# A change to a kernel

A Trainium2 kernel in Tile for eight cores. Each change is traced through the code before it is run; then its result is given, and at the end why.

## The inputs

From the reference program:

~~~python
kernel_name = 'mk_flamingo_gated_d1_seqx_r4_1efb4c'
~~~

The reference program's inputs, by name, type and shape, before any split over the cores:

~~~text
x: bfloat16 [8, 256, 512]
ctx_512: bfloat16 [8, 256, 128]
g_xattn: bfloat16 [1]
g_ffn: bfloat16 [1]
L0_xattn_q_norm_w: bfloat16 [512]
L0_xattn_k_norm_w: bfloat16 [128]
L0_xattn_w_out: bfloat16 [512, 512]
L0_ffn_A: bfloat16 [64, 16, 512]
L0_ffn_B: bfloat16 [64, 512, 16]
L0_ffn_W: bfloat16 [512, 512]
L0_ffn_bias: bfloat16 [512]
~~~

## The kernel

This version passes the check below.

~~~python
import contextlib
import math
import numpy as np
import ml_dtypes
import concourse.bass as bass
import concourse.tile as tile
from concourse import mybir
from concourse.libnrt import PhysicalAddress, get_dma_mask_from_physical, logical_to_physical_core_id
BF = mybir.dt.bfloat16
F16 = mybir.dt.float16
F32 = mybir.dt.float32
ALU = mybir.AluOpType
ACTF = mybir.ActivationFunctionType
ENG = mybir.EngineType
T = 256
C = 512
NT = 2
HD = 32
EPS = 1e-5
def input_shard_spec():
    ax = ("core_a", "core_b", "hbm")
    return {"x": (ax, None, None), "ctx_512": (ax, None, None)}
def _consts():
    inv = 1.0 / 10000.0 ** (np.arange(0, HD, 2, dtype=np.float32) / HD)
    fr = np.outer(np.arange(T, dtype=np.float32), inv)
    emb = np.concatenate([fr, fr], -1)
    cos, sin = np.cos(emb), np.sin(emb)
    sgn = np.concatenate([-np.ones(16), np.ones(16)])
    sin = sin * sgn[None]
    cos = cos.reshape(NT, 128, HD).transpose(1, 0, 2).reshape(128, NT * HD)
    sin = sin.reshape(NT, 128, HD).transpose(1, 0, 2).reshape(128, NT * HD)
    p = np.arange(128)
    ident = np.eye(128)
    bd = (p[:, None] // 64 == p[None, :] // 64) / 16.0
    ff = (p[:, None] % 64 == np.arange(64)[None, :]) * 1.0
    cm = (p[None, :] >= p[:, None]) * 1.0
    parts = dict(cm=cm, cos=cos, sin=sin, ident=ident, bd=bd, ff=ff)
    off, o = {}, 0
    for k, v in parts.items():
        off[k] = (o, v.shape[1])
        o += v.shape[1]
    arr = np.concatenate(list(parts.values()), 1).astype(ml_dtypes.bfloat16)
    return arr, off
def kernel(tc, ins, outs):
    nc = tc.nc
    x, ctx = ins["x"], ins["ctx_512"]
    wo_d, A_d, B_d, W_d = (ins[k][:] for k in ("L0_xattn_w_out", "L0_ffn_A", "L0_ffn_B", "L0_ffn_W"))
    out = outs[0][:]
    carr, coff = _consts()
    cdram = nc.inline_tensor(carr)
    with contextlib.ExitStack() as st:
        sb = st.enter_context(tc.sbuf_pool(name="sb", bufs=1))
        wk = st.enter_context(tc.sbuf_pool(name="wk", bufs=2))
        big = st.enter_context(tc.psum_pool(name="big", bufs=2))
        one = st.enter_context(tc.psum_pool(name="one", bufs=4))
        x_sb = sb.tile([128, NT, C], BF, name="x_sb")
        cst = sb.tile([128, carr.shape[1]], BF, name="cst")
        ctx_sb = sb.tile([128, NT, 128], BF, name="ctx_sb")
        qw = sb.tile([128, C], BF, name="qw")
        kw = sb.tile([128, 128], BF, name="kw")
        g2 = sb.tile([128, 2], BF, name="g2")
        bias_b = sb.tile([128, C], BF, name="bias_b")
        w_sb = sb.tile([128, 4, C], BF, name="w_sb")
        wo_sb = sb.tile([128, 4, C], BF, name="wo_sb")
        A_sb = sb.tile([128, 8, C], BF, name="A_sb")
        B_sb = sb.tile([128, 8200], BF, name="B_sb")
        mine = [sb.tile([128, C], BF, name=f"mine{t}") for t in range(NT)]
        recv = [sb.tile([128, 8, n], BF, name=f"recv{i}") for i, n in enumerate((512, 256, 256))]
        outv = out.rearrange("r (t p) c -> p r t c", p=128)
        xv = x[0].rearrange("(t p) c -> p t c", p=128)
        nc.sync.dma_start(out=x_sb[:, 0], in_=xv[:, 0])
        nc.scalar.dma_start(out=cst[:], in_=cdram[:, :])
        nc.sync.dma_start(out=ctx_sb[:], in_=ctx[0].rearrange("(t p) c -> p t c", p=128))
        nc.scalar.dma_start(out=kw[:], in_=ins["L0_xattn_k_norm_w"][:].partition_broadcast(128))
        nc.sync.dma_start(out=qw[:], in_=ins["L0_xattn_q_norm_w"][:].partition_broadcast(128))
        nc.sync.dma_start(out=x_sb[:, 1], in_=xv[:, 1])
        nc.scalar.dma_start(out=g2[:, 0:1], in_=ins["g_xattn"][:].partition_broadcast(128))
        nc.scalar.dma_start(out=g2[:, 1:2], in_=ins["g_ffn"][:].partition_broadcast(128))
        nc.sync.dma_start(out=wo_sb[:], in_=wo_d.rearrange("(a p) e -> p a e", p=128))
        Av = A_d.rearrange("a (rh r8) h -> rh a r8 h", rh=2)
        nc.sync.dma_start(out=A_sb[0:64], in_=Av[0])
        nc.sync.dma_start(out=A_sb[64:128], in_=Av[1])
        nc.sync.dma_start(out=w_sb[:], in_=W_d.rearrange("(a p) e -> p a e", p=128))
        nc.sync.dma_start(out=bias_b[:], in_=ins["L0_ffn_bias"][:].partition_broadcast(128))
        Bv = B_d.rearrange("a j r -> a (j r)")
        nc.sync.dma_start(out=B_sb[0:64, 8:8200], in_=Bv)
        nc.sync.dma_start(out=B_sb[64:128, 0:8192], in_=Bv)
        def cc(name):
            o, n = coff[name]
            return cst[:, o : o + n]
        ident, bd, ff = cc("ident"), cc("bd"), cc("ff")
        cosv = cc("cos").rearrange("p (t d) -> p t d", t=NT)
        sinv = cc("sin").rearrange("p (t d) -> p t d", t=NT)
        nc.scalar.preload_act_table_set("exp_and_others")
        zz = sb.tile([128, 512], BF, name="zz")
        nc.vector.memset(zz[:], 0.0)
        npw = sb.tile([128, 3], F32, name="npw")
        nc.gpsimd.memset(npw[:, 0:2], -0.5)
        nc.gpsimd.memset(npw[:, 2:3], -1.0)
        id16 = sb.tile([128, 128], F16, name="id16")
        krz = sb.tile([128, NT, 4, 128], BF, name="krz")
        vau = sb.tile([128, NT, 4, 34], BF, name="vau")
        nc.gpsimd.memset(krz[:], 0.0)
        nc.gpsimd.memset(vau[:, :, :, 32:34], 1.0)
        ssq = sb.tile([128, NT], F32, name="ssq")
        junk = sb.tile([128, 128], BF, name="junk")
        rk = sb.tile([128, NT], F32, name="rk")
        SC = 1.0 / math.sqrt(HD)
        def warm(n):
            ps = one.tile([128, 512], F32, name="tp")
            for _ in range(n):
                nc.tensor.matmul(ps[:], zz[:, 0:128], zz[:], start=True, stop=True)
        def flat(ap):
            n = len(ap.shape)
            return ap if n == 2 else ap.rearrange("p a b -> p (a b)") if n == 3 else ap.rearrange("p a b c -> p (a b c)")
        def power(dst, src, a, b):
            nc.gpsimd.tensor_scalar(dst, src, a, b, ALU.mult, ALU.add)
            nc.gpsimd.tensor_tensor(dst, dst, npw[:, 0 : dst.shape[1]], ALU.pow)
        def rot(dst, src, sn, nh):
            v = lambda a: a.rearrange("p h (s d) -> p h s d", s=2)
            for s in range(2):
                nc.vector.tensor_tensor(
                    v(dst)[:, :, s, :], v(src)[:, :, 1 - s, :], sn[:, s * 16 : s * 16 + 16].unsqueeze(1).broadcast_to([128, nh, 16]), ALU.mult
                )
        kn = sb.tile([128, NT, 4, 32], BF, name="kn")
        k1 = sb.tile([128, NT, 4, 32], BF, name="k1")
        k2 = sb.tile([128, NT, 4, 32], BF, name="k2")
        kTz = sb.tile([128, NT, 4, 128], BF, name="kTz")
        def k_path():
            nc.vector.tensor_tensor(
                kn[:].rearrange("p t a b -> p t (a b)"), ctx_sb[:], kw[:].unsqueeze(1).broadcast_to([128, NT, 128]), ALU.mult
            )
            nc.vector.tensor_tensor(k1[:], kn[:], cosv.unsqueeze(2).broadcast_to([128, NT, 4, HD]), ALU.mult)
            v = lambda a: a[:].rearrange("p t c (s d) -> p t c s d", s=2)
            for s in range(2):
                nc.vector.tensor_tensor(
                    v(k2)[:, :, :, s, :],
                    v(kn)[:, :, :, 1 - s, :],
                    sinv[:, :, s * 16 : s * 16 + 16].unsqueeze(2).broadcast_to([128, NT, 4, 16]),
                    ALU.mult,
                )
            for t in range(NT):
                kout = krz[:, t].rearrange("p a b -> p (a b)").rearrange("p (x d) -> p x d", d=32)[:, 0:16:5, :]
                nc.vector.tensor_tensor(kout, k1[:, t], k2[:, t], ALU.add)
        def k_T():
            ps = one.tile([128, 1024], BF, name="tp")
            for t in range(NT):
                for c in range(4):
                    nc.tensor.transpose(ps[:, (t * 4 + c) * 128 : (t * 4 + c) * 128 + 128], krz[:, t, c, :], ident)
            for t in range(NT):
                nc.scalar.copy(kTz[:, t].rearrange("p a b -> p (a b)"), ps[:, t * 512 : t * 512 + 512])
        qT = sb.tile([128, NT, 4, 128], BF, name="qT")
        qr_ = {}
        st_ = {}
        def q_stats(t):
            st6 = wk.tile([128, 6], F32, name="st6")
            mv_ = wk.tile([128, 2], F32, name="mv_")
            r = wk.tile([128, 1], F32, name="r")
            nc.vector.bn_stats(st6[:], x_sb[:, t, :])
            nc.vector.bn_aggr(mv_[:], st6[:])
            power(r[:], mv_[:, 1:2], 1.0 + EPS, EPS * EPS)
            st_[t] = dict(mv_=mv_, r=r)
        def q_scales(t):
            d = st_[t]
            rr = wk.tile([128, 1], F32, name="rr")
            er = wk.tile([128, 1], F32, name="er")
            nc.gpsimd.tensor_scalar(rr[:], d["r"][:], 16.0, None, ALU.min)
            nc.gpsimd.tensor_scalar(er[:], rr[:], rr[:], EPS, ALU.mult, ALU.mult)
            d.update(rr=rr, er=er)
        def q_norm(t):
            d = st_[t]
            q = wk.tile([128, 16, HD], BF, name="q")
            f = q[:].rearrange("p h d -> p (h d)")
            if t == 0:
                nc.vector.tensor_scalar(f, x_sb[:, t, :], d["mv_"][:, 0:1], d["r"][:], ALU.subtract, ALU.mult)
            else:
                mr = wk.tile([128, 1], F32, name="mr")
                nc.gpsimd.tensor_scalar(mr[:], d["mv_"][:, 0:1], d["r"][:], -1.0, ALU.mult, ALU.mult)
                nc.scalar.activation(f, x_sb[:, t, :], ACTF.Identity, scale=d["r"][:], bias=mr[:])
            d["q"] = q
        def q_rope(t):
            q = st_[t]["q"]
            qn = wk.tile([128, 16, HD], BF, name="qn")
            q1 = wk.tile([128, 16, HD], BF, name="q1")
            q2 = wk.tile([128, 16, HD], BF, name="q2")
            qr = wk.tile([128, C], BF, name="qr")
            f = lambda a: a[:].rearrange("p h d -> p (h d)")
            nc.vector.tensor_tensor(f(qn), f(q), qw[:], ALU.mult)
            nc.vector.tensor_tensor(q1[:], qn[:], cosv[:, t, :].unsqueeze(1).broadcast_to([128, 16, HD]), ALU.mult)
            rot(q2[:], qn[:], sinv[:, t], 16)
            vin = lambda a: a[:].rearrange("p (c n) d -> p c n d", c=4)
            vout = qr[:].rearrange("p (n c d) -> p c n d", c=4, n=4)
            nc.vector.tensor_tensor(vout, vin(q1), vin(q2), ALU.add)
            qr_[t] = qr
        def q_T(t):
            ps = one.tile([128, 1024], BF, name="tp")
            for n in range(4):
                nc.tensor.transpose(ps[:, n * 128 : n * 128 + 128], qr_[t][:, n * 128 : n * 128 + 128], ident)
            nc.scalar.copy(qT[:, t].rearrange("p n q -> p (n q)"), ps[:, 0:512])
        tg = sb.tile([128, 2], F32, name="tg")
        def tanh_g(i):
            s = tg[:, i : i + 1]
            nc.scalar.activation(s, g2[:, i : i + 1], ACTF.Exp, scale=2.0)
            nc.gpsimd.tensor_scalar(s, s, 1.0, None, ALU.add)
            nc.gpsimd.tensor_tensor(s, s, npw[:, 2:3], ALU.pow)
            nc.gpsimd.tensor_scalar(s, s, -2.0, 1.0, ALU.mult, ALU.add)
        woT = sb.tile([128, 4, C], BF, name="woT")
        AT = sb.tile([128, 4, 8, 128], BF, name="AT")
        WT = sb.tile([128, 4, C], BF, name="WT")
        tgb = sb.tile([128, C], F32, name="tgb")
        def tr_sq(src, k2, evac):
            ps = one.tile([128, 1024], BF, name="tp")
            for k in range(2):
                for jc in range(4):
                    nc.tensor.transpose(
                        ps[:, k * 512 + jc * 128 : k * 512 + jc * 128 + 128], src[:, jc, (k2 * 2 + k) * 128 : (k2 * 2 + k) * 128 + 128], ident
                    )
            evac(ps)
        def wo_T(k2):
            def evac(ps):
                dst = woT[:, k2 * 2 : k2 * 2 + 2, :].rearrange("p a b -> p (a b)")
                if False:
                    nc.scalar.activation(dst, ps[:], ACTF.Copy, scale=tg[:, 0:1])
                else:
                    nc.vector.tensor_scalar(dst, ps[:], tg[:, 0:1], None, ALU.mult)
            tr_sq(wo_sb, k2, evac)
        def W_T(k2):
            tr_sq(w_sb, k2, lambda ps: nc.vector.tensor_copy(WT[:, k2 * 2 : k2 * 2 + 2, :].rearrange("p a b -> p (a b)"), ps[:]))
        def A_T(hc, eng):
            ps = one.tile([128, 1024], BF, name="tp")
            for r8 in range(8):
                nc.tensor.transpose(ps[:, r8 * 128 : r8 * 128 + 128], A_sb[:, r8, hc * 128 : hc * 128 + 128], ident)
            dst = AT[:, hc].rearrange("p a b -> p (a b)")
            if eng == "v":
                nc.vector.tensor_copy(dst, ps[:])
            else:
                nc.scalar.copy(dst, ps[:])
        PT = sb.tile([128, 3, 4, 4, 128], BF, name="PT")
        def S_pair(t, kt, cp):
            u = t + kt
            ps = big.tile([128, 2, 512], F32, name="big")
            for k in range(2):
                c = cp * 2 + k
                nc.tensor.matmul(ps[:, k], kTz[:, kt, c, :], qT[:, t, :, :], start=True, stop=True)
            dst = PT[:, u, cp * 2 : cp * 2 + 2]
            nc.scalar.activation(dst.rearrange("p a n q -> p (a n q)"), flat(ps[:]), ACTF.Exp, scale=rk[:, kt : kt + 1])
            if kt == t:
                nc.vector.tensor_tensor(PT[:, u, cp * 2 + 1], PT[:, u, cp * 2 + 1], cc("cm").unsqueeze(1).broadcast_to([128, 4, 128]), ALU.mult)
                for k in range(1):
                    d = PT[:, u, cp * 2 + k]
                    nc.gpsimd.affine_select(d, d, [[0, 4], [1, 128]], ALU.is_ge, 0.0, base=0, channel_multiplier=-1)
        X_ = {}
        def PV(t):
            pso = [one.tile([128, 8, 64], F32, name="tp") for _ in range(2)]
            for h in range(16):
                c, n = divmod(h, 4)
                for kt in range(t + 1):
                    nc.tensor.matmul(
                        pso[h // 8][:, h % 8, 0:33], PT[:, t + kt, c, n, :], vau[:, kt, c, 0:33], start=kt == 0, stop=kt == t, skip_group_check=True
                    )
            O = wk.tile([128, 16, HD], BF, name="O")
            rs = wk.tile([128, 16, 1], F32, name="rs")
            for b in range(2):
                nc.vector.reciprocal(rs[:, b * 8 : b * 8 + 8], pso[b][:, :, 32:33])
                nc.vector.tensor_tensor(
                    O[:, b * 8 : b * 8 + 8, :], pso[b][:, :, 0:32], rs[:, b * 8 : b * 8 + 8].broadcast_to([128, 8, HD]), ALU.mult
                )
            ps = one.tile([128, 1024], BF, name="tp")
            for i in range(4):
                nc.tensor.transpose(ps[:, i * 128 : i * 128 + 128], O[:, i * 4 : i * 4 + 4, :].rearrange("p h d -> p (h d)"), ident)
            OT = wk.tile([128, 4, 128], BF, name="OT")
            nc.vector.tensor_copy(flat(OT[:]), ps[:, 0:512])
            X_[t] = dict(OT=OT)
        def outproj(t):
            d = X_[t]
            psX = one.tile([128, 512], F32, name="tp")
            for i in range(4):
                nc.tensor.matmul(psX[:], d["OT"][:, i, :], woT[:, i, :], start=i == 0, stop=i == 3)
            x2 = wk.tile([128, C], F32, name="x2")
            s2 = wk.tile([128, 1], F32, name="s2")
            nc.vector.scalar_tensor_tensor(x2[:], psX[:], 1.0, x_sb[:, t, :], ALU.mult, ALU.add, accum_out=s2[:])
            s2r = wk.tile([128, 1], F32, name="s2r")
            rr = st_[t]["rr"]
            nc.vector.tensor_scalar(s2r[:], s2[:], rr[:], 1.0 / 512, ALU.mult, ALU.mult)
            xc = wk.tile([128, C], F16, name="xc")
            nc.vector.tensor_scalar(xc[:], x2[:], rr[:], s2r[:], ALU.mult, ALU.subtract)
            x2b = wk.tile([128, C], F32, name="x2b")
            if t == 0:
                nc.gpsimd.tensor_scalar(tgb[:], bias_b[:], tg[:, 1:2], None, ALU.mult)
            nc.gpsimd.tensor_tensor(x2b[:], x2[:], tgb[:], ALU.add)
            ps = one.tile([128, 1024], F16, name="tp")
            for hc in range(4):
                nc.tensor.transpose(ps[:, hc * 128 : hc * 128 + 128], xc[:, hc * 128 : hc * 128 + 128], id16[:])
            xT = wk.tile([128, 4, 128], F16, name="xT")
            nc.vector.tensor_copy(flat(xT[:]), ps[:, 0:512])
            d.update(x2b=x2b, xT=xT, xc=xc)
        def r2_path(t):
            d = X_[t]
            r2 = wk.tile([128, 1], F32, name="r2")
            junk2 = wk.tile([128, C], BF, name="junk2")
            nc.scalar.activation(junk2[:], d["xc"][:], ACTF.Square, accum_out=r2[:])
            power(r2[:], r2[:], 1.0 / 512, st_[t]["er"][:])
            nc.gpsimd.tensor_tensor(r2[:], r2[:], tg[:, 1:2], ALU.mult)
            d["r2"] = r2
        def vecs(t):
            d = X_[t]
            psV = big.tile([128, 8, 128], F32, name="big")
            sq = wk.tile([128, 8, 128], BF, name="sq")
            vb = wk.tile([128, 8, 128], BF, name="vb")
            for r8 in range(8):
                for hc in range(4):
                    nc.tensor.matmul(psV[:, r8, :], AT[:, hc, r8, :], d["xT"][:, hc, :], start=hc == 0, stop=hc == 3, skip_group_check=True)
                if r8 % 4 == 3:
                    g = slice(r8 - 3, r8 + 1)
                    nc.scalar.activation(flat(sq[:, g]), flat(psV[:, g]), ACTF.Square)
            nc.scalar.copy(flat(vb[:]), flat(psV[:]))
            d.update(sq=sq, vb=vb)
        def route(t):
            d = X_[t]
            psN = one.tile([128, 64], F32, name="tp")
            for r8 in range(8):
                nc.tensor.matmul(psN[:], d["sq"][:, r8, :], ff, start=r8 == 0, stop=r8 == 7)
            top = wk.tile([128, 8], F32, name="top")
            nc.vector.max(top[:], psN[:])
            mask = wk.tile([128, 2, 64], BF, name="mask")
            nc.vector.tensor_scalar(mask[:], psN[:].unsqueeze(1).broadcast_to([128, 2, 64]), top[:, 3:4], None, ALU.is_ge)
            psM = one.tile([128, 128], BF, name="tp")
            nc.tensor.transpose(psM[:], mask[:].rearrange("p a b -> p (a b)"), ident)
            mE = wk.tile([128, 128], BF, name="mE")
            nc.vector.tensor_copy(mE[:], psM[:])
            d["mE"] = mE
            mv = wk.tile([128, 8, 128], BF, name="mv")
            for k in range(2):
                g = slice(k * 4, k * 4 + 4)
                nc.vector.tensor_tensor(mv[:, g], d["vb"][:, g], mE[:].unsqueeze(1).broadcast_to([128, 4, 128]), ALU.mult)
            d["mv"] = mv
        def base(t, halves):
            d = X_[t]
            d["psF"] = {}
            for h0, h1 in halves:
                psF = one.tile([128, 512], F32, name="tp")
                for hc in range(4):
                    nc.tensor.matmul(psF[:, h0:h1], d["xT"][:, hc, :], WT[:, hc, h0:h1], start=hc == 0, stop=False)
                d["psF"][h0] = psF
        Bs = B_sb[:, 8:8200].rearrange("p (j r) -> p j r", r=16)
        def expand(t):
            d = X_[t]
            psE = big.tile([128, 8, 128], F32, name="big")
            ub = wk.tile([128, 4, 128], BF, name="ub")
            u = wk.tile([128, 8, 128], BF, name="u")
            for k in range(2):
                g = slice(k * 4, k * 4 + 4)
                nc.tensor.matmul(psE[:, g, :], bd, d["mv"][:, g, :])
            nc.scalar.copy(flat(ub[:]), flat(psE[:, 4:8]))
            for k in range(2):
                g = slice(k * 4, k * 4 + 4)
                src = ub[:] if k else psE[:, g]
                nc.vector.tensor_tensor(u[:, g], src, d["mE"][:].unsqueeze(1).broadcast_to([128, 4, 128]), ALU.mult)
            d["u"] = u
        def delta(t, h0, h1):
            d = X_[t]
            for r8 in range(8):
                nc.tensor.matmul(d["psF"][h0][:, h0:h1], d["u"][:, r8, :], Bs[:, h0:h1, r8], start=False, stop=r8 == 7)
        def final(t, h0, h1):
            d = X_[t]
            nc.vector.scalar_tensor_tensor(mine[t][:, h0:h1], d["psF"][h0][:, h0:h1], d["r2"][:], d["x2b"][:, h0:h1], ALU.mult, ALU.add)
        def gather(col, sends, recvs):
            for arm in tc.SwitchCoreId([ENG.Pool, ENG.SP], n=128):
                rank = arm.logical % 8
                dst_phys = logical_to_physical_core_id(arm.logical - rank, arm.node_id_4, trn_type="TRN2")
                pa = PhysicalAddress.from_phys(dst_phys, node_id=arm.node_id_4)
                mask_ = get_dma_mask_from_physical(arm.pa.phys, dst_phys)
                if rank != 0:
                    eng = [e for e in range(16) if mask_ >> e & 1]
                    for s, t, h0, h1 in sends:
                        col.remote_dma(
                            recv[s][:, rank],
                            mine[t][:, h0:h1],
                            remote_sem=col.sems[s],
                            pid=pa.pnc,
                            routing_id=pa.rid,
                            dma_engine_mask=sum(1 << e for e in eng[:8]),
                        )
                else:
                    for s, t, h0, h1 in sends:
                        col.wait_entry_barrier(synchronizes=[recv[s][:]])
                        nc.sync.dma_start(out=outv[:, 0, t, h0:h1], in_=mine[t][:, h0:h1])
                    for s, t, h0, h1 in recvs:
                        col.wait_inc(col.sems[s], 7 * 8, acquire=[recv[s][:]])
                        nc.sync.dma_start(out=outv[:, 1:8, t, h0:h1], in_=recv[s][:, 1:8])
        pieces = [(0, 0, 0, 512), (1, 1, 0, 256), (2, 1, 256, 512)]
        with tc.collective(replica_groups=[list(range(8))], shared_outs=[r[:] for r in recv], sems=3) as col:
            warm(8)
            q_stats(0)
            k_path()
            nc.vector.tensor_copy(id16[:], ident)
            for t in range(NT):
                nc.scalar.activation(junk[:], ctx_sb[:, t, :], ACTF.Square, accum_out=ssq[:, t : t + 1])
            power(rk[:], ssq[:], 32.0 / 128, 32 * EPS)
            k_T()
            warm(3)
            q_norm(0)
            q_rope(0)
            q_stats(1)
            q_T(0)
            q_norm(1)
            S_pair(0, 0, 0)
            S_pair(0, 0, 1)
            q_rope(1)
            tanh_g(0)
            tanh_g(1)
            wo_T(0)
            for t in range(NT):
                nc.gpsimd.tensor_copy(vau[:, t, :, 0:32], ctx_sb[:, t, :].rearrange("p (c d) -> p c d", d=HD))
            q_T(1)
            wo_T(1)
            for t in range(NT):
                q_scales(t)
            A_T(0, "v")
            S_pair(1, 0, 0)
            PV(0)
            S_pair(1, 0, 1)
            A_T(1, "v")
            outproj(0)
            S_pair(1, 1, 0)
            A_T(2, "s")
            A_T(3, "v")
            S_pair(1, 1, 1)
            vecs(0)
            PV(1)
            W_T(0)
            r2_path(0)
            route(0)
            outproj(1)
            W_T(1)
            base(0, [(0, 512)])
            expand(0)
            vecs(1)
            delta(0, 0, 512)
            final(0, 0, 512)
            gather(col, pieces[:1], [])
            r2_path(1)
            base(1, [(0, 256), (256, 512)])
            route(1)
            expand(1)
            gather(col, [], pieces[:1])
            delta(1, 0, 256)
            final(1, 0, 256)
            gather(col, pieces[1:2], [])
            delta(1, 256, 512)
            final(1, 256, 512)
            gather(col, pieces[2:], pieces[1:])
~~~

## The check

Each version is built for the chip and then run in the instruction-level simulator with its race detector on. The run must end, and the outputs must be finite and agree with the reference within bounds. A version can fail by a data race, a semaphore race, a deadlock, NaN or inf, wrong values, a read of memory that it has not written, or a refusal by the build. The simulator fills memory that was never written with NaN and refuses most reads of bytes that still belong to an earlier tile. Tile gives a tile its slot at its first write; tiles of one tag take their slots in the order in which the code first writes them, while other ready work may be reordered; a deadlock over slots is found when the kernel is built.

## Change 1, to the kernel above

~~~diff
--- before.py
+++ after.py
@@ -17,6 +17,7 @@
 NT = 2
 HD = 32
 EPS = 1e-5
+LIMIT = 128
 def input_shard_spec():
     ax = ("core_a", "core_b", "hbm")
     return {"x": (ax, None, None), "ctx_512": (ax, None, None)}
@@ -94,9 +95,9 @@
         nc.scalar.preload_act_table_set("exp_and_others")
         zz = sb.tile([128, 512], BF, name="zz")
         nc.vector.memset(zz[:], 0.0)
-        npw = sb.tile([128, 3], F32, name="npw")
+        npw = sb.tile([128, 4], F32, name="npw")
         nc.gpsimd.memset(npw[:, 0:2], -0.5)
-        nc.gpsimd.memset(npw[:, 2:3], -1.0)
+        nc.gpsimd.memset(npw[:, 2:4], -1.0)
         id16 = sb.tile([128, 128], F16, name="id16")
         krz = sb.tile([128, NT, 4, 128], BF, name="krz")
         vau = sb.tile([128, NT, 4, 34], BF, name="vau")
@@ -105,7 +106,6 @@
         ssq = sb.tile([128, NT], F32, name="ssq")
         junk = sb.tile([128, 128], BF, name="junk")
         rk = sb.tile([128, NT], F32, name="rk")
-        SC = 1.0 / math.sqrt(HD)
         def warm(n):
             ps = one.tile([128, 512], F32, name="tp")
             for _ in range(n):
@@ -171,14 +171,9 @@
             d = st_[t]
             q = wk.tile([128, 16, HD], BF, name="q")
             f = q[:].rearrange("p h d -> p (h d)")
-            if t == 0:
-                nc.vector.tensor_scalar(f, x_sb[:, t, :], d["mv_"][:, 0:1], d["r"][:], ALU.subtract, ALU.mult)
-            else:
-                mr = wk.tile([128, 1], F32, name="mr")
-                nc.gpsimd.tensor_scalar(mr[:], d["mv_"][:, 0:1], d["r"][:], -1.0, ALU.mult, ALU.mult)
-                nc.scalar.activation(f, x_sb[:, t, :], ACTF.Identity, scale=d["r"][:], bias=mr[:])
+            nc.vector.tensor_scalar(f, x_sb[:, t, :], d["mv_"][:, 0:1], d["r"][:], ALU.subtract, ALU.mult)
             d["q"] = q
-        def q_rope(t):
+        def q_rope(t, between=()):
             q = st_[t]["q"]
             qn = wk.tile([128, 16, HD], BF, name="qn")
             q1 = wk.tile([128, 16, HD], BF, name="q1")
@@ -186,8 +181,12 @@
             qr = wk.tile([128, C], BF, name="qr")
             f = lambda a: a[:].rearrange("p h d -> p (h d)")
             nc.vector.tensor_tensor(f(qn), f(q), qw[:], ALU.mult)
+            if between:
+                between[0]()
             nc.vector.tensor_tensor(q1[:], qn[:], cosv[:, t, :].unsqueeze(1).broadcast_to([128, 16, HD]), ALU.mult)
             rot(q2[:], qn[:], sinv[:, t], 16)
+            if between:
+                between[1]()
             vin = lambda a: a[:].rearrange("p (c n) d -> p c n d", c=4)
             vout = qr[:].rearrange("p (n c d) -> p c n d", c=4, n=4)
             nc.vector.tensor_tensor(vout, vin(q1), vin(q2), ALU.add)
@@ -198,172 +197,247 @@
                 nc.tensor.transpose(ps[:, n * 128 : n * 128 + 128], qr_[t][:, n * 128 : n * 128 + 128], ident)
             nc.scalar.copy(qT[:, t].rearrange("p n q -> p (n q)"), ps[:, 0:512])
         tg = sb.tile([128, 2], F32, name="tg")
-        def tanh_g(i):
-            s = tg[:, i : i + 1]
-            nc.scalar.activation(s, g2[:, i : i + 1], ACTF.Exp, scale=2.0)
-            nc.gpsimd.tensor_scalar(s, s, 1.0, None, ALU.add)
-            nc.gpsimd.tensor_tensor(s, s, npw[:, 2:3], ALU.pow)
-            nc.gpsimd.tensor_scalar(s, s, -2.0, 1.0, ALU.mult, ALU.add)
+        def tanh_act():
+            nc.scalar.activation(tg[:], g2[:], ACTF.Exp, scale=2.0)
+        def tanh_pool():
+            nc.gpsimd.tensor_scalar(tg[:], tg[:], 1.0, None, ALU.add)
+            nc.gpsimd.tensor_tensor(tg[:], tg[:], npw[:, 2:4], ALU.pow)
+            nc.gpsimd.tensor_scalar(tg[:], tg[:], -2.0, 1.0, ALU.mult, ALU.add)
         woT = sb.tile([128, 4, C], BF, name="woT")
         AT = sb.tile([128, 4, 8, 128], BF, name="AT")
         WT = sb.tile([128, 4, C], BF, name="WT")
         tgb = sb.tile([128, C], F32, name="tgb")
-        def tr_sq(src, k2, evac):
+        tp_ = {}
+        def evac(eng, dst, src):
+            if eng == "v":
+                nc.vector.tensor_copy(dst, src)
+            else:
+                nc.scalar.copy(dst, src)
+        def sq_T(key, src, k2):
             ps = one.tile([128, 1024], BF, name="tp")
             for k in range(2):
                 for jc in range(4):
-                    nc.tensor.transpose(
-                        ps[:, k * 512 + jc * 128 : k * 512 + jc * 128 + 128], src[:, jc, (k2 * 2 + k) * 128 : (k2 * 2 + k) * 128 + 128], ident
-                    )
-            evac(ps)
-        def wo_T(k2):
-            def evac(ps):
-                dst = woT[:, k2 * 2 : k2 * 2 + 2, :].rearrange("p a b -> p (a b)")
-                if False:
-                    nc.scalar.activation(dst, ps[:], ACTF.Copy, scale=tg[:, 0:1])
-                else:
-                    nc.vector.tensor_scalar(dst, ps[:], tg[:, 0:1], None, ALU.mult)
-            tr_sq(wo_sb, k2, evac)
-        def W_T(k2):
-            tr_sq(w_sb, k2, lambda ps: nc.vector.tensor_copy(WT[:, k2 * 2 : k2 * 2 + 2, :].rearrange("p a b -> p (a b)"), ps[:]))
-        def A_T(hc, eng):
+                    o = k * 512 + jc * 128
+                    nc.tensor.transpose(ps[:, o : o + 128], src[:, jc, (k2 * 2 + k) * 128 : (k2 * 2 + k) * 128 + 128], ident)
+            tp_[key, k2] = ps
+        def sq_E(key, dst, k2, eng):
+            evac(eng, dst[:, k2 * 2 : k2 * 2 + 2, :].rearrange("p a b -> p (a b)"), tp_.pop((key, k2))[:])
+        def A_T(hc):
             ps = one.tile([128, 1024], BF, name="tp")
             for r8 in range(8):
                 nc.tensor.transpose(ps[:, r8 * 128 : r8 * 128 + 128], A_sb[:, r8, hc * 128 : hc * 128 + 128], ident)
-            dst = AT[:, hc].rearrange("p a b -> p (a b)")
-            if eng == "v":
-                nc.vector.tensor_copy(dst, ps[:])
-            else:
-                nc.scalar.copy(dst, ps[:])
+            tp_["A", hc] = ps
+        def A_E(hc, eng):
+            evac(eng, AT[:, hc].rearrange("p a b -> p (a b)"), tp_.pop(("A", hc))[:])
         PT = sb.tile([128, 3, 4, 4, 128], BF, name="PT")
-        def S_pair(t, kt, cp):
-            u = t + kt
+        rsall = sb.tile([128, NT, 16, 1], F32, name="rsall")
+        X_ = [dict(), dict()]
+        def tl(t, name, shape, dt):
+            if name not in X_[t]:
+                X_[t][name] = sb.tile(shape, dt, name=f"{name}_{t}")
+            return X_[t][name]
+        def S_mm(t, kt, cp):
             ps = big.tile([128, 2, 512], F32, name="big")
             for k in range(2):
-                c = cp * 2 + k
-                nc.tensor.matmul(ps[:, k], kTz[:, kt, c, :], qT[:, t, :, :], start=True, stop=True)
-            dst = PT[:, u, cp * 2 : cp * 2 + 2]
+                nc.tensor.matmul(ps[:, k], kTz[:, kt, cp * 2 + k, :], qT[:, t, :, :], start=True, stop=True)
+            dst = PT[:, t + kt, cp * 2 : cp * 2 + 2]
             nc.scalar.activation(dst.rearrange("p a n q -> p (a n q)"), flat(ps[:]), ACTF.Exp, scale=rk[:, kt : kt + 1])
-            if kt == t:
-                nc.vector.tensor_tensor(PT[:, u, cp * 2 + 1], PT[:, u, cp * 2 + 1], cc("cm").unsqueeze(1).broadcast_to([128, 4, 128]), ALU.mult)
-                for k in range(1):
-                    d = PT[:, u, cp * 2 + k]
-                    nc.gpsimd.affine_select(d, d, [[0, 4], [1, 128]], ALU.is_ge, 0.0, base=0, channel_multiplier=-1)
-        X_ = {}
-        def PV(t):
-            pso = [one.tile([128, 8, 64], F32, name="tp") for _ in range(2)]
-            for h in range(16):
+        def mask_pool(t, c):
+            d = PT[:, 2 * t, c]
+            nc.gpsimd.affine_select(d, d, [[0, 4], [1, 128]], ALU.is_ge, 0.0, base=0, channel_multiplier=-1)
+        def mask_dve(t, c):
+            d = PT[:, 2 * t, c]
+            nc.vector.tensor_tensor(d, d, cc("cm").unsqueeze(1).broadcast_to([128, 4, 128]), ALU.mult)
+        def pv(t, b):
+            ps = one.tile([128, 8, 64], F32, name="tp")
+            for h in range(b * 8, b * 8 + 8):
                 c, n = divmod(h, 4)
                 for kt in range(t + 1):
-                    nc.tensor.matmul(
-                        pso[h // 8][:, h % 8, 0:33], PT[:, t + kt, c, n, :], vau[:, kt, c, 0:33], start=kt == 0, stop=kt == t, skip_group_check=True
-                    )
-            O = wk.tile([128, 16, HD], BF, name="O")
-            rs = wk.tile([128, 16, 1], F32, name="rs")
-            for b in range(2):
-                nc.vector.reciprocal(rs[:, b * 8 : b * 8 + 8], pso[b][:, :, 32:33])
-                nc.vector.tensor_tensor(
-                    O[:, b * 8 : b * 8 + 8, :], pso[b][:, :, 0:32], rs[:, b * 8 : b * 8 + 8].broadcast_to([128, 8, HD]), ALU.mult
-                )
+                    nc.tensor.matmul(ps[:, h % 8, 0:33], PT[:, t + kt, c, n, :], vau[:, kt, c, 0:33], start=kt == 0, stop=kt == t, skip_group_check=True)
+            tp_["O", t, b] = ps
+        def norm(t, b):
+            ps = tp_.pop(("O", t, b))
+            O = tl(t, "O", [128, 16, HD], BF)
+            g = slice(b * 8, b * 8 + 8)
+            nc.vector.reciprocal(rsall[:, t, g], ps[:, :, 32:33])
+            nc.vector.tensor_tensor(O[:, g, :], ps[:, :, 0:32], rsall[:, t, g].broadcast_to([128, 8, HD]), ALU.mult)
+        def o_T(t):
+            O = X_[t]["O"]
             ps = one.tile([128, 1024], BF, name="tp")
             for i in range(4):
                 nc.tensor.transpose(ps[:, i * 128 : i * 128 + 128], O[:, i * 4 : i * 4 + 4, :].rearrange("p h d -> p (h d)"), ident)
-            OT = wk.tile([128, 4, 128], BF, name="OT")
-            nc.vector.tensor_copy(flat(OT[:]), ps[:, 0:512])
-            X_[t] = dict(OT=OT)
-        def outproj(t):
-            d = X_[t]
-            psX = one.tile([128, 512], F32, name="tp")
+            tp_["OT", t] = ps
+        def o_E(t, eng):
+            evac(eng, flat(tl(t, "OT", [128, 4, 128], BF)[:]), tp_.pop(("OT", t))[:, 0:512])
+        def op_mm(t):
+            ps = one.tile([128, 512], F32, name="tp")
             for i in range(4):
-                nc.tensor.matmul(psX[:], d["OT"][:, i, :], woT[:, i, :], start=i == 0, stop=i == 3)
-            x2 = wk.tile([128, C], F32, name="x2")
-            s2 = wk.tile([128, 1], F32, name="s2")
-            nc.vector.scalar_tensor_tensor(x2[:], psX[:], 1.0, x_sb[:, t, :], ALU.mult, ALU.add, accum_out=s2[:])
-            s2r = wk.tile([128, 1], F32, name="s2r")
-            rr = st_[t]["rr"]
+                nc.tensor.matmul(ps[:], X_[t]["OT"][:, i, :], woT[:, i, :], start=i == 0, stop=i == 3)
+            tp_["X", t] = ps
+        def x2_a(t):
+            x2, s2 = tl(t, "x2", [128, C], F32), tl(t, "s2", [128, 1], F32)
+            nc.vector.scalar_tensor_tensor(x2[:], tp_.pop(("X", t))[:], tg[:, 0:1], x_sb[:, t, :], ALU.mult, ALU.add, accum_out=s2[:])
+        def x2_b(t):
+            x2, s2, rr = X_[t]["x2"], X_[t]["s2"], st_[t]["rr"]
+            s2r, xc = tl(t, "s2r", [128, 1], F32), tl(t, "xc", [128, C], F16)
             nc.vector.tensor_scalar(s2r[:], s2[:], rr[:], 1.0 / 512, ALU.mult, ALU.mult)
-            xc = wk.tile([128, C], F16, name="xc")
             nc.vector.tensor_scalar(xc[:], x2[:], rr[:], s2r[:], ALU.mult, ALU.subtract)
-            x2b = wk.tile([128, C], F32, name="x2b")
-            if t == 0:
-                nc.gpsimd.tensor_scalar(tgb[:], bias_b[:], tg[:, 1:2], None, ALU.mult)
-            nc.gpsimd.tensor_tensor(x2b[:], x2[:], tgb[:], ALU.add)
+        def x2_bias(t):
+            nc.gpsimd.tensor_tensor(tl(t, "x2b", [128, C], F32)[:], X_[t]["x2"][:], tgb[:], ALU.add)
+        def x_T(t):
+            xc = X_[t]["xc"]
             ps = one.tile([128, 1024], F16, name="tp")
             for hc in range(4):
                 nc.tensor.transpose(ps[:, hc * 128 : hc * 128 + 128], xc[:, hc * 128 : hc * 128 + 128], id16[:])
-            xT = wk.tile([128, 4, 128], F16, name="xT")
-            nc.vector.tensor_copy(flat(xT[:]), ps[:, 0:512])
-            d.update(x2b=x2b, xT=xT, xc=xc)
-        def r2_path(t):
-            d = X_[t]
-            r2 = wk.tile([128, 1], F32, name="r2")
-            junk2 = wk.tile([128, C], BF, name="junk2")
-            nc.scalar.activation(junk2[:], d["xc"][:], ACTF.Square, accum_out=r2[:])
+            tp_["xT", t] = ps
+        def x_E(t, eng):
+            evac(eng, flat(tl(t, "xT", [128, 4, 128], F16)[:]), tp_.pop(("xT", t))[:, 0:512])
+        def r2_act(t):
+            nc.scalar.activation(tl(t, "junk2", [128, C], BF)[:], X_[t]["xc"][:], ACTF.Square, accum_out=tl(t, "r2", [128, 1], F32)[:])
+        def r2_pool(t):
+            r2 = X_[t]["r2"]
             power(r2[:], r2[:], 1.0 / 512, st_[t]["er"][:])
             nc.gpsimd.tensor_tensor(r2[:], r2[:], tg[:, 1:2], ALU.mult)
-            d["r2"] = r2
-        def vecs(t):
-            d = X_[t]
-            psV = big.tile([128, 8, 128], F32, name="big")
-            sq = wk.tile([128, 8, 128], BF, name="sq")
-            vb = wk.tile([128, 8, 128], BF, name="vb")
+        def v_mm(t, r0, r1):
+            if r0 == 0:
+                tp_["V", t] = big.tile([128, 8, 128], F32, name="big")
+            for r8 in range(r0, r1):
+                for hc in range(4):
+                    nc.tensor.matmul(tp_["V", t][:, r8, :], AT[:, hc, r8, :], X_[t]["xT"][:, hc, :], start=hc == 0, stop=hc == 3, skip_group_check=True)
+        def v_sq(t, r0, r1):
+            nc.scalar.activation(flat(tl(t, "sq", [128, 8, 128], BF)[:, r0:r1]), flat(tp_["V", t][:, r0:r1]), ACTF.Square)
+        def v_b(t):
+            nc.scalar.copy(flat(tl(t, "vb", [128, 8, 128], BF)[:]), flat(tp_.pop(("V", t))[:]))
+        def n2(t):
+            ps = one.tile([128, 64], F32, name="tp")
             for r8 in range(8):
-                for hc in range(4):
-                    nc.tensor.matmul(psV[:, r8, :], AT[:, hc, r8, :], d["xT"][:, hc, :], start=hc == 0, stop=hc == 3, skip_group_check=True)
-                if r8 % 4 == 3:
-                    g = slice(r8 - 3, r8 + 1)
-                    nc.scalar.activation(flat(sq[:, g]), flat(psV[:, g]), ACTF.Square)
-            nc.scalar.copy(flat(vb[:]), flat(psV[:]))
-            d.update(sq=sq, vb=vb)
-        def route(t):
-            d = X_[t]
-            psN = one.tile([128, 64], F32, name="tp")
-            for r8 in range(8):
-                nc.tensor.matmul(psN[:], d["sq"][:, r8, :], ff, start=r8 == 0, stop=r8 == 7)
-            top = wk.tile([128, 8], F32, name="top")
-            nc.vector.max(top[:], psN[:])
-            mask = wk.tile([128, 2, 64], BF, name="mask")
-            nc.vector.tensor_scalar(mask[:], psN[:].unsqueeze(1).broadcast_to([128, 2, 64]), top[:, 3:4], None, ALU.is_ge)
-            psM = one.tile([128, 128], BF, name="tp")
-            nc.tensor.transpose(psM[:], mask[:].rearrange("p a b -> p (a b)"), ident)
-            mE = wk.tile([128, 128], BF, name="mE")
-            nc.vector.tensor_copy(mE[:], psM[:])
-            d["mE"] = mE
-            mv = wk.tile([128, 8, 128], BF, name="mv")
-            for k in range(2):
-                g = slice(k * 4, k * 4 + 4)
-                nc.vector.tensor_tensor(mv[:, g], d["vb"][:, g], mE[:].unsqueeze(1).broadcast_to([128, 4, 128]), ALU.mult)
-            d["mv"] = mv
-        def base(t, halves):
-            d = X_[t]
-            d["psF"] = {}
-            for h0, h1 in halves:
-                psF = one.tile([128, 512], F32, name="tp")
-                for hc in range(4):
-                    nc.tensor.matmul(psF[:, h0:h1], d["xT"][:, hc, :], WT[:, hc, h0:h1], start=hc == 0, stop=False)
-                d["psF"][h0] = psF
+                nc.tensor.matmul(ps[:], X_[t]["sq"][:, r8, :], ff, start=r8 == 0, stop=r8 == 7)
+            tp_["N", t] = ps
+        def top(t):
+            ps = tp_.pop(("N", t))
+            tp8, mask = tl(t, "top", [128, 8], F32), tl(t, "mask", [128, 2, 64], BF)
+            nc.vector.max(tp8[:], ps[:])
+            nc.vector.tensor_scalar(mask[:], ps[:].unsqueeze(1).broadcast_to([128, 2, 64]), tp8[:, 3:4], None, ALU.is_ge)
+        def m_T(t):
+            ps = one.tile([128, 128], BF, name="tp")
+            nc.tensor.transpose(ps[:], X_[t]["mask"][:].rearrange("p a b -> p (a b)"), ident)
+            tp_["M", t] = ps
+        def m_E(t):
+            nc.vector.tensor_copy(tl(t, "mE", [128, 128], BF)[:], tp_.pop(("M", t))[:])
+        def m4(t):
+            return X_[t]["mE"][:].unsqueeze(1).broadcast_to([128, 4, 128])
+        def mv(t, k):
+            g = slice(k * 4, k * 4 + 4)
+            nc.vector.tensor_tensor(tl(t, "mv", [128, 8, 128], BF)[:, g], X_[t]["vb"][:, g], m4(t), ALU.mult)
+        def vE(t, k):
+            ps = one.tile([128, 4, 128], F32, name="tp")
+            nc.tensor.matmul(ps[:], bd, X_[t]["mv"][:, k * 4 : k * 4 + 4, :])
+            tp_["E", t, k] = ps
+        def ub(t):
+            nc.scalar.copy(flat(tl(t, "ub", [128, 4, 128], BF)[:]), flat(tp_.pop(("E", t, 1))[:]))
+        def u(t, k):
+            src = X_[t]["ub"][:] if k else tp_.pop(("E", t, 0))[:]
+            nc.vector.tensor_tensor(tl(t, "u", [128, 8, 128], BF)[:, k * 4 : k * 4 + 4], src, m4(t), ALU.mult)
+        def base(t, h0, h1):
+            ps = one.tile([128, 512], F32, name="tp")
+            for hc in range(4):
+                nc.tensor.matmul(ps[:, h0:h1], X_[t]["xT"][:, hc, :], WT[:, hc, h0:h1], start=hc == 0, stop=False)
+            tp_["F", t, h0] = ps
         Bs = B_sb[:, 8:8200].rearrange("p (j r) -> p j r", r=16)
-        def expand(t):
-            d = X_[t]
-            psE = big.tile([128, 8, 128], F32, name="big")
-            ub = wk.tile([128, 4, 128], BF, name="ub")
-            u = wk.tile([128, 8, 128], BF, name="u")
-            for k in range(2):
-                g = slice(k * 4, k * 4 + 4)
-                nc.tensor.matmul(psE[:, g, :], bd, d["mv"][:, g, :])
-            nc.scalar.copy(flat(ub[:]), flat(psE[:, 4:8]))
-            for k in range(2):
-                g = slice(k * 4, k * 4 + 4)
-                src = ub[:] if k else psE[:, g]
-                nc.vector.tensor_tensor(u[:, g], src, d["mE"][:].unsqueeze(1).broadcast_to([128, 4, 128]), ALU.mult)
-            d["u"] = u
-        def delta(t, h0, h1):
-            d = X_[t]
-            for r8 in range(8):
-                nc.tensor.matmul(d["psF"][h0][:, h0:h1], d["u"][:, r8, :], Bs[:, h0:h1, r8], start=False, stop=r8 == 7)
+        def delta(t, h0, h1, r0=0, r1=8):
+            for r8 in range(r0, r1):
+                nc.tensor.matmul(tp_["F", t, h0][:, h0:h1], X_[t]["u"][:, r8, :], Bs[:, h0:h1, r8], start=False, stop=r8 == 7)
         def final(t, h0, h1):
             d = X_[t]
-            nc.vector.scalar_tensor_tensor(mine[t][:, h0:h1], d["psF"][h0][:, h0:h1], d["r2"][:], d["x2b"][:, h0:h1], ALU.mult, ALU.add)
+            nc.vector.scalar_tensor_tensor(mine[t][:, h0:h1], tp_.pop(("F", t, h0))[:, h0:h1], d["r2"][:], d["x2b"][:, h0:h1], ALU.mult, ALU.add)
+        okt = sb.tile([128, 2, NT * 16], BF, name="okt")
+        flag = sb.tile([1, 1], mybir.dt.int32, name="flag")
+        fmin = sb.tile([1, 1], F32, name="fmin")
+        def flag_a():
+            r = rsall[:].rearrange("p t h o -> p (t h o)")
+            nc.gpsimd.tensor_scalar(okt[:, 0], r, 1e-20, None, ALU.is_gt)
+            nc.gpsimd.tensor_scalar(okt[:, 1], r, 1e20, None, ALU.is_lt)
+            nc.gpsimd.tensor_tensor(okt[:, 0], okt[:, 0], okt[:, 1], ALU.mult)
+        def flag_mm():
+            ps = one.tile([128, 32], F32, name="tp")
+            nc.tensor.matmul(ps[0:1, :], vau[:, 0, 0, 32:33], okt[:, 0])
+            tp_["flag"] = ps
+        def flag_b():
+            nc.vector.tensor_reduce(fmin[:], tp_.pop("flag")[0:1, :], mybir.AxisListType.X, ALU.min)
+            nc.vector.tensor_copy(flag[:], fmin[:])
+        def safe_attention():
+            mq = sb.tile([128, 128], BF, name="mq")
+            nm = sb.tile([128, NT, 16], BF, name="nm")
+            nm2 = sb.tile([128, 2, 4], F32, name="nm2")
+            nc.gpsimd.memset(mq[:], 0.0)
+            nc.gpsimd.affine_select(mq[:], mq[:], [[-1, 128]], ALU.is_ge, -1e30, base=0, channel_multiplier=1)
+            for t in range(NT):
+                nc.vector.tensor_scalar(krz[:, t].rearrange("p a b -> p (a b)"), krz[:, t].rearrange("p a b -> p (a b)"), rk[:, t : t + 1], None, ALU.mult)
+            k_T()
+            for t in range(NT):
+                for n in range(4):
+                    for kt in range(t + 1):
+                        ps = big.tile([128, 2, 512], F32, name="big")
+                        if kt == t:
+                            nc.tensor.matmul(ps[:, 0], ident, mq[:].unsqueeze(1).broadcast_to([128, 4, 128]), start=True, stop=False)
+                        nc.tensor.matmul(ps[:, 0], qT[:, t, n, :], kTz[:, kt, :, :], start=kt != t, stop=True)
+                        nc.vector.tensor_reduce(nm2[:, kt], ps[:, 0].rearrange("p (c k) -> p c k", c=4), mybir.AxisListType.X, ALU.max, negate=True)
+                    o = nm[:, t].rearrange("p (c n) -> p c n", n=4)[:, :, n]
+                    if t == 0:
+                        nc.vector.tensor_copy(o, nm2[:, 0])
+                    else:
+                        nc.vector.tensor_tensor(o, nm2[:, 0], nm2[:, 1], ALU.min)
+                for kt in range(t + 1):
+                    for c in range(4):
+                        ps = big.tile([128, 2, 512], F32, name="big")
+                        nc.tensor.matmul(ps[:, 0], kTz[:, kt, c, :], qT[:, t, :, :], start=True, stop=False, skip_group_check=True)
+                        for n in range(4):
+                            nc.tensor.matmul(
+                                ps[:, 0, n * 128 : n * 128 + 128],
+                                nm[:, t, c * 4 + n : c * 4 + n + 1].broadcast_to([128, 128]),
+                                ident,
+                                start=False,
+                                stop=True,
+                                skip_group_check=True,
+                            )
+                        nc.scalar.activation(PT[:, t + kt, c].rearrange("p n q -> p (n q)"), ps[:, 0], ACTF.Exp)
+                        if kt == t:
+                            mask_pool(t, c)
+                for b in range(2):
+                    pv(t, b)
+                    norm(t, b)
+        def to_xT(t):
+            o_T(t)
+            o_E(t, "v")
+            op_mm(t)
+            x2_a(t)
+            x2_b(t)
+            x2_bias(t)
+            x_T(t)
+            x_E(t, "v")
+            r2_act(t)
+            r2_pool(t)
+        def to_u(t):
+            v_mm(t, 0, 8)
+            v_sq(t, 0, 8)
+            v_b(t)
+            n2(t)
+            top(t)
+            m_T(t)
+            m_E(t)
+            for k in range(2):
+                mv(t, k)
+                vE(t, k)
+            ub(t)
+            for k in range(2):
+                u(t, k)
+        def guard():
+            rv = nc.values_load(flag[:], engines=[ENG.PE, ENG.Activation, ENG.DVE, ENG.Pool], min_val=0, max_val=128)
+            with tc.If(rv < LIMIT):
+                safe_attention()
+                to_xT(0)
+                to_u(0)
+                to_xT(1)
         def gather(col, sends, recvs):
             for arm in tc.SwitchCoreId([ENG.Pool, ENG.SP], n=128):
                 rank = arm.logical % 8
@@ -389,60 +463,128 @@
                         col.wait_inc(col.sems[s], 7 * 8, acquire=[recv[s][:]])
                         nc.sync.dma_start(out=outv[:, 1:8, t, h0:h1], in_=recv[s][:, 1:8])
         pieces = [(0, 0, 0, 512), (1, 1, 0, 256), (2, 1, 256, 512)]
-        with tc.collective(replica_groups=[list(range(8))], shared_outs=[r[:] for r in recv], sems=3) as col:
+        with tc.collective(replica_groups=[list(range(8))], shared_outs=[r[:] for r in recv], sems=3) as col, tc.manual_schedule():
             warm(8)
             q_stats(0)
             k_path()
-            nc.vector.tensor_copy(id16[:], ident)
             for t in range(NT):
                 nc.scalar.activation(junk[:], ctx_sb[:, t, :], ACTF.Square, accum_out=ssq[:, t : t + 1])
             power(rk[:], ssq[:], 32.0 / 128, 32 * EPS)
             k_T()
+            tanh_act()
+            tanh_pool()
             warm(3)
             q_norm(0)
             q_rope(0)
             q_stats(1)
             q_T(0)
+            sq_T("wo", wo_sb, 0)
+            sq_T("wo", wo_sb, 1)
+            sq_E("wo", woT, 0, "v")
+            S_mm(0, 0, 0)
+            S_mm(0, 0, 1)
             q_norm(1)
-            S_pair(0, 0, 0)
-            S_pair(0, 0, 1)
-            q_rope(1)
-            tanh_g(0)
-            tanh_g(1)
-            wo_T(0)
-            for t in range(NT):
-                nc.gpsimd.tensor_copy(vau[:, t, :, 0:32], ctx_sb[:, t, :].rearrange("p (c d) -> p c d", d=HD))
+            mask_pool(0, 0)
+            mask_pool(0, 2)
+            q_rope(1, [lambda: mask_dve(0, 1), lambda: mask_dve(0, 3)])
+            sq_E("wo", woT, 1, "s")
+            pv(0, 0)
+            norm(0, 0)
             q_T(1)
-            wo_T(1)
+            pv(0, 1)
+            norm(0, 1)
+            nc.vector.tensor_copy(id16[:], ident)
             for t in range(NT):
                 q_scales(t)
-            A_T(0, "v")
-            S_pair(1, 0, 0)
-            PV(0)
-            S_pair(1, 0, 1)
-            A_T(1, "v")
-            outproj(0)
-            S_pair(1, 1, 0)
-            A_T(2, "s")
-            A_T(3, "v")
-            S_pair(1, 1, 1)
-            vecs(0)
-            PV(1)
-            W_T(0)
-            r2_path(0)
-            route(0)
-            outproj(1)
-            W_T(1)
-            base(0, [(0, 512)])
-            expand(0)
-            vecs(1)
-            delta(0, 0, 512)
+            S_mm(1, 0, 0)
+            o_T(0)
+            o_E(0, "v")
+            A_T(0)
+            S_mm(1, 0, 1)
+            A_E(0, "v")
+            op_mm(0)
+            A_T(1)
+            x2_a(0)
+            A_E(1, "s")
+            x2_b(0)
+            A_T(2)
+            x_T(0)
+            A_E(2, "v")
+            A_T(3)
+            x_E(0, "v")
+            nc.gpsimd.tensor_scalar(tgb[:], bias_b[:], tg[:, 1:2], None, ALU.mult)
+            x2_bias(0)
+            S_mm(1, 1, 0)
+            A_E(3, "s")
+            v_mm(0, 0, 4)
+            S_mm(1, 1, 1)
+            mask_pool(1, 0)
+            mask_dve(1, 1)
+            v_mm(0, 4, 8)
+            v_sq(0, 0, 4)
+            mask_pool(1, 2)
+            mask_dve(1, 3)
+            v_sq(0, 4, 7)
+            v_sq(0, 7, 8)
+            sq_T("W", w_sb, 0)
+            pv(1, 0)
+            norm(1, 0)
+            n2(0)
+            top(0)
+            pv(1, 1)
+            norm(1, 1)
+            v_b(0)
+            m_T(0)
+            m_E(0)
+            flag_a()
+            o_T(1)
+            o_E(1, "s")
+            mv(0, 0)
+            mv(0, 1)
+            op_mm(1)
+            vE(0, 0)
+            vE(0, 1)
+            flag_mm()
+            sq_T("W", w_sb, 1)
+            ub(0)
+            sq_E("W", WT, 0, "s")
+            r2_act(0)
+            r2_pool(0)
+            x2_a(1)
+            u(0, 0)
+            x2_b(1)
+            flag_b()
+            u(0, 1)
+            x2_bias(1)
+            x_T(1)
+            x_E(1, "v")
+            sq_E("W", WT, 1, "s")
+            r2_act(1)
+            r2_pool(1)
+            guard()
+            v_mm(1, 0, 8)
+            v_sq(1, 0, 4)
+            v_sq(1, 4, 7)
+            v_sq(1, 7, 8)
+            base(0, 0, 512)
+            delta(0, 0, 512, 0, 4)
+            n2(1)
+            v_b(1)
+            delta(0, 0, 512, 4, 8)
+            top(1)
+            m_T(1)
+            m_E(1)
             final(0, 0, 512)
             gather(col, pieces[:1], [])
-            r2_path(1)
-            base(1, [(0, 256), (256, 512)])
-            route(1)
-            expand(1)
+            base(1, 0, 256)
+            mv(1, 0)
+            mv(1, 1)
+            vE(1, 0)
+            vE(1, 1)
+            base(1, 256, 512)
+            ub(1)
+            u(1, 0)
+            u(1, 1)
             gather(col, [], pieces[:1])
             delta(1, 0, 256)
             final(1, 0, 256)
~~~

### Trace

1. The hunks in order.
 - `LIMIT = 128` is added.
 - `npw` grows from 3 to 4 columns, and `SC` goes.
 - `q_norm` is now VectorE only, and `q_rope` gains two callbacks.
 - `tanh_act`/`tanh_pool` work on both gate columns of `tg`.
 - `tr_sq`, `wo_T`, `W_T` and `A_T` split into a transpose half and an evacuation half joined through `tp_`. `woT` is no longer scaled by `tg`.
 - `S_pair` and `PV` split into `S_mm`, masks, `pv`, `norm`, `o_T`, `o_E`. The later stages split likewise, and `wk` tiles become `sb` tiles named per `t`.
 - `expand` moves its PSUM from tag `big` to tag `tp`.
 - `rsall`, `okt`, `flag`, `fmin`, `safe_attention` and `guard` are new.
 - The body gains `tc.manual_schedule()` and a new call order. The old block of `tanh_g`, `wo_T(0)` and the `vau` copies is deleted from it.

2. `npw`: columns 0:2 hold -0.5 and 2:4 hold -1.0. `tanh_pool` uses `npw[:, 2:4]`, shape [128, 2], against `tg` [128, 2]. `power` still slices from 0 with width 1 or 2. All four columns are written.

3. The gate: `tg[:]` gets Exp(2g), plus 1, to the power -1, then times -2 plus 1, which is tanh g. `woT` used to be scaled by `tg[:, 0:1]`; now `x2_a` computes `psX * tg[:, 0:1] + x_sb`. The same product arrives at `x2`, with fp32 scaling. `tanh_pool()` stands before `x2_a(0)`. The values agree.

4. `q_norm(1)` on VectorE computes (x - mean) * r, which equals scale r with bias -mean*r. `mr` is gone and has no other reader. Closed by the `ALU.subtract, ALU.mult` line.

5. Masks for block 0: `mask_pool(0,0)`, `mask_pool(0,2)`, and `mask_dve(0,1)`, `mask_dve(0,3)` inside `q_rope(1, ...)`. All four c are covered before `pv(0, 0)`, which reads c = 0, 1 and `pv(0, 1)`, c = 2, 3. For t = 1: pool 0 and 2, DVE 1 and 3, all before `pv(1, 0)`. `PT[:, 2*t]` matches u = t + kt for kt = t.

6. Tag `tp`, four slots, live tiles in code order. "wo" 0 and 1 are emptied before `pv(0, 0)`. Through `A_T(3)`, no more than two tiles are live together in code order: for example those of `A_T(2)` and `x_T(0)`. At `sq_T("W", w_sb, 0)` the tile W0 stays live for long. `m_T(0)` finds the `pv(1,0)`, `n2(0)` and `pv(1,1)` tiles already read by `norm` and `top`, so slots are free.

7. Could `flag_mm` deadlock? At that call W0, X of t = 1, E(0,0) and E(0,1) are live: four, and flag is the fifth. The releases that follow are `ub(0)` on ScalarE, which reads E(0,1), `sq_E("W", WT, 0, "s")` on ScalarE, and `x2_a(1)` and `u(0, 0)` on VectorE, of which `u(0, 0)` reads E(0,0). `ub(0)` needs only `vE(0, 1)`, which stands before `flag_mm` on TensorE. None of the four needs flag. `flag_b` comes after `x2_a(1)` and `u(0, 0)` on VectorE, so the flag read does not hold the releases. `sq_T("W", w_sb, 1)` then takes another of these. With slots taken as they free, no cycle appears. How the builder under `manual_schedule` chooses a slot in that spot is not printed.

8. Tag `big`, two slots: `S_mm(1,1,0)`, V of t = 0, then `S_mm(1,1,1)`, which needs the first one's Exp, issued inside `S_mm` earlier. V is emptied by `v_b(0)` before `v_mm(1, 0, 8)`. Nothing waits backwards.

9. Accumulation: `base` opens with `start=hc == 0` and `delta` continues in the same tile with `start=False`; each piece has its own `tp` tile. In `pv` each column group starts at kt = 0 and completes before the next h starts, so a cleared bit harms no open group. The Trainium skill's page on PSUM states that `first_mm` clears bits over the bank and not data.

10. Operand legality for new instructions: `flag_a` runs on GpSimd with SBUF operands only (`okt`, `rsall`). `x2_bias` likewise. `flag_mm` contracts `vau[:, 0, 0, 32:33]` [128, 1] with `okt[:, 0]` [128, 32], writing [1, 32] in PSUM. `flag_b` reads it on VectorE. `rsall` is wholly written by the four `norm` calls before `flag_a`. No illegal port.

11. Space: most per-t `sb` tiles replace two-buffer `wk` tiles of the same size. The growth is small.

12. Now the deleted block, line by line. `tanh_g(0)` and `tanh_g(1)` are replaced by `tanh_act`/`tanh_pool`. `wo_T(0)` is replaced by `sq_T`/`sq_E`. The remaining deleted lines are `nc.gpsimd.tensor_copy(vau[:, t, :, 0:32], ctx_sb[:, t, :]...)` for t = 0, 1. Who writes `vau[:, :, :, 0:32]` now? The remaining writer is `nc.gpsimd.memset(vau[:, :, :, 32:34], 1.0)`, which covers columns 32 and 33 only. `k_path` is unchanged and writes `kn`, `k1`, `k2`, `krz`. The added functions name `vau` in `pv` and `flag_mm`, both as reads. `safe_attention` calls `pv` and never fills `vau`. No line writes columns 0:32.

13. First reader: `pv(0, 0)`, h = 0, c = 0, n = 0, kt = 0: `nc.tensor.matmul(ps[:, 0, 0:33], PT[:, 0, 0, 0, :], vau[:, 0, 0, 0:33], ...)`. Of the 33 moving columns, column 32 is 1.0 and columns 0 to 31 were never written. The tile has its slot already, through the memset, so nothing stops the build on a missing tile. The middle trip h = 5 (c = 1) and the last, h = 15 (c = 3), read the same gap. The values would be NaN from the fill, passing through `O`, `OT`, `x2` and on to the output.

14. Does the guard rescue or alter this? `rsall` comes from column 32, the row sums, which is finite, so the flag reads normal and the branch is skipped. It would reread `vau` anyway.

15. Weighing: the unwritten `vau[:, :, :, 0:32]` is certain on every schedule, since no writer exists, and the first read is in `pv(0, 0)`. The only earlier rival is a builder refusal over `tp` slots around `flag_mm`, which the release lines of step 7 do not support. The forecast is failure by a read of memory never written, with NaN as its visible consequence.

Verdict before the run: it reads memory that it has not written, or goes out of bounds (chance of passing: 2 in 100).

### Result

The version read memory that it had not written, or went out of bounds.

~~~text
concourse.bass_interp.WorkerFailure: Worker process crashed during simulation: 1 (exit code 1), 2 (exit code 1), 3 (exit code 1), 4 (exit code 1), 5 (exit code 1), 6 (exit code 1), 7 (exit code 1), 8 (exit code 1)
Worker 1 raised RuntimeError: Attempt to read data for sbuf tensor vau_146 (id: 26) accessed memory that's partially uninitialized
(The other workers' errors are in this exception's `raised`, and on stderr.)
~~~

## Trying a fix

Steps 12 and 13 found this fault: `vau_146` in the message is `vau`, partially uninitialized in columns 0:32, which `pv` reads. The repair restores the two Pool copies from `ctx_sb`, directly after `tanh_pool()`, ahead of `pv(0, 0)` in the manually scheduled body.

~~~diff
--- before.py
+++ after.py
@@ -474,4 +474,6 @@
             tanh_act()
             tanh_pool()
+            for t in range(NT):
+                nc.gpsimd.tensor_copy(vau[:, t, :, 0:32], ctx_sb[:, t, :].rearrange("p (c d) -> p c d", d=HD))
             warm(3)
             q_norm(0)
~~~

The copies fill columns 0:32 for both `t` and all four groups, beside the ones in 32:34, so every `pv` operand is written. They need only `ctx_sb` and take no new tile, so slots and space stay as built. The remaining risk is a second fault that the early stop hid, in the guard's branch, the unscaled `woT` or the gathers under `manual_schedule`; their producers, traced through the code, look complete, so a pass is likely. Chance of passing: 88 in 100.

The patched version passed the check.

The run confirms that the two copies leave no unwritten read on the paths taken and that no other fault shows; the patched version was not run on a chip. The patch cures the fault and gives up no part of the change. By the code the flag is 128 when every value in `rsall` lies within the bounds of `flag_a`, and the guard's branch is then skipped. The run prints no flag, so nothing shows that the branch's body, though built, was exercised. The copies could equally stand on Pool just ahead of `mask_pool(0, 0)`.

## Why change 1 failed

The deciding rule, that a version can fail by a read of memory never written, comes from the stated check and the message. Before the change, the two copies filled the value columns ahead of `PV(0)`, and the memset only added the columns of ones. A chip would be harmed too, although not run: by the code the V operand would be whatever bytes SBUF held, and the attention output would be built on them.

The trace in hindsight. Steps 12 and 13 decided it, by listing the deleted lines, finding what the remaining writer covers, and naming a first reader.

Step 13 is false in one detail: "The values would be NaN from the fill, passing through" to the output. The simulator refused the read itself, with `RuntimeError`, so no value passed on; step 15's "with NaN as its visible consequence" falls with it. Step 13 also runs two calls together: the loop of `pv(0, 0)` ends at h = 7 (c = 1), and h = 15 (c = 3) belongs to `pv(0, 1)`, which reads the same unwritten columns. The message names the tensor but not the instruction, so the matmul of `pv(0, 0)` is the likely reader.

Step 7 left the slot order around `flag_mm` partly to the unprinted behaviour of the builder. The failing version reached simulation, so its build found no slot deadlock there, and the patched version ran to the end with the same tiles.

To carry over. When a rewrite splits helpers and reorders the call sequence, list each deleted statement and find who now writes the columns it wrote, especially where a memset still covers only part of the columns that a matmul reads.
